# A change to a kernel

A Trainium2 kernel in Tile. Each change is traced through the code before it is run; then its result is given, and at the end why.

## The inputs

From the reference program:

~~~python
kernel_name = 'mk_adaln_attn_ffn_d1_seqx_r4_c9ca4f'
~~~

The reference program's inputs, by name, type and shape:

~~~text
x: float32 [4, 512, 512]
fside_BxSxS_0: float32 [4, 512, 512]
cond_512: float32 [4, 128]
L0_cond_w: float32 [512]
L0_cond_u: float32 [512]
L0_attn_ln1_g: float32 [512]
L0_attn_ln1_b: float32 [512]
L0_attn_ln2_g: float32 [512]
L0_attn_ln2_b: float32 [512]
L0_attn_tm_w: float32 [512]
L0_attn_tm_u: float32 [512]
L0_attn_tm_mu_r: float32 [512]
L0_attn_tm_mu_k: float32 [512]
L0_attn_tm_mu_v: float32 [512]
L0_attn_tm_Wr: float32 [512, 512]
L0_attn_tm_Wk: float32 [512, 512]
L0_attn_tm_Wv: float32 [512, 512]
L0_attn_tm_Wout: float32 [512, 512]
L0_attn_cm_mu_r: float32 [512]
L0_attn_cm_mu_k: float32 [512]
L0_attn_cm_Wr: float32 [512, 512]
L0_attn_cm_Wk: float32 [512, 512]
L0_attn_cm_Wv: float32 [512, 512]
L0_cond2_w: float32 [512]
L0_cond2_u: float32 [512]
L0_ffn_gate_w: float32 [32, 512]
L0_ffn_gate_bias: float32 [32]
L0_ffn_fc1_w: float32 [256, 512]
L0_ffn_fc2_w: float32 [512, 256]
L0_ffn_w1: float32 [32, 256, 256]
L0_ffn_w2: float32 [32, 256, 256]
L0_ffn_shared_up_w: float32 [1024, 512]
L0_ffn_shared_down_w: float32 [512, 1024]
~~~

## The kernel

This version passes the check below. Parts that the changes do not touch are left out, as marked.

~~~python
import math
from contextlib import ExitStack
import concourse.bass as bass
import concourse.tile as tile
from concourse import mybir
from concourse._compat import with_exitstack
from concourse.masks import make_identity, make_upper_triangular
F32 = mybir.dt.float32
AF = mybir.ActivationFunctionType
ALU = mybir.AluOpType
AX = mybir.AxisListType
P = 128
B = 4
T = 512
C = 512
NC = C // P
E = 32
G = 4
EG = E // G
NT = T // P
BIG = 3.0e38
K = 8
NI = B * NT
ROWS = B * T
REGION = ROWS + P
PAIRS = 80
MIXED = 16
WIDTH = 256 + E + 1
SUMS = 4
EXP30 = math.exp(30.0)
UNIT = NC * T
VECS = [
    "L0_cond_w", "L0_cond_u", "L0_cond2_w", "L0_cond2_u",
    "L0_attn_ln1_g", "L0_attn_ln1_b", "L0_attn_ln2_g", "L0_attn_ln2_b", "L0_attn_tm_u",
    "L0_attn_tm_mu_r", "L0_attn_tm_mu_k", "L0_attn_tm_mu_v", "L0_attn_cm_mu_r", "L0_attn_cm_mu_k",
]
@with_exitstack
def model_kernel(ctx: ExitStack, tc: tile.TileContext, a: dict, out: bass.AP):
    nc = tc.nc
    const = ctx.enter_context(tc.tile_pool(name="const", bufs=1))
    keep = ctx.enter_context(tc.tile_pool(name="keep", bufs=1))
    dram = ctx.enter_context(tc.tile_pool(name="dram", bufs=1, space=bass.MemoryType.DRAM))
    big = keep.tile([P, 16 * UNIT], F32, tag="big", name="big")
    def views(first, n, count):
        o = first * UNIT
        return [big[:, o + i * n : o + (i + 1) * n] for i in range(count)]
    class Ring:
        def __init__(self, all_views):
            self.all, self.i = all_views, -1
        def __call__(self):
            self.i += 1
            return self.all[self.i % len(self.all)]
    def chunked(v, n=NC):
        return v.rearrange("p (c t) -> p c t", c=n)
    done = [None]
    def product(dst, lhs, rhs, n):
        for k in range(n):
            done[0] = nc.tensor.matmul(dst, lhsT=lhs(k), rhs=rhs(k), start=(k == 0), stop=(k == n - 1))
    ab = ctx.enter_context(ExitStack())
    psum = ab.enter_context(tc.tile_pool(name="psum", bufs=4, space=bass.MemoryType.PSUM))
    cpool = ab.enter_context(tc.tile_pool(name="cpool", bufs=1))
    bp = ab.enter_context(tc.tile_pool(name="bpool", bufs=1))
    def acc_tile():
        return psum.tile([P, 2, T], F32, tag="ps", name="ps")
    used = 0
    def ring(n, count, chunks=None):
        nonlocal used
        vs = [big[:, used + i * n : used + (i + 1) * n] for i in range(count)]
        used += n * count
        return Ring([chunked(v, chunks) for v in vs] if chunks else vs)
    y_ring = ring(UNIT, 3, NC)
    w_ring = ring(UNIT, 3, NC)
    m_ring = ring(UNIT, 3, NC)
    d_ring = ring(UNIT, 2, NC)
    g_ring = ring(UNIT, 1, NC)
    r_ring = ring(2 * T, 2, 2)
    h_ring = ring(UNIT, 1, NC)
    z_ring = ring(UNIT, 1, NC)
    z_ring.all.append(cpool.tile([P, NC, T], F32, tag="z", name="z"))
    step_rings = {"fnum": ring(T, 2), "euv": ring(T, 1)}
    assert used <= 16 * UNIT
    lat_ring = Ring([cpool.tile([P, NT, WIDTH], F32, tag=f"lat{i}", name="lat") for i in range(2)])
    side = cpool.tile([P, 10 * T], F32, tag="side", name="side")
# ... lines 84 to 87 left out
    step_rings["k"].all += ring(T, 1).all
    assert used <= 16 * UNIT
    zero = z_ring.all[0].rearrange("p c t -> p (c t)")
    z_again = {0: y_ring.all[1], 1: y_ring.all[2], 2: y_ring.all[1]}
    sh_own = bp.tile([P, NC, T], F32, tag="sh", name="sh")
    shs = [[sh_own, chunked(views(13, UNIT, 1)[0])], [sh_own, chunked(side[:, :UNIT])]]
    halves_at = [views(9, 2 * T, 4), views(9, 2 * T, 1) + [side[:, UNIT + i * 2 * T : UNIT + (i + 1) * 2 * T] for i in range(3)]]
    bases = [[[chunked(v, 2) for v in vs[:2]], [chunked(v, 2) for v in vs[2:]]] for vs in halves_at]
    ET = mybir.EngineType
    written = ctx.enter_context(ExitStack())
    written.enter_context(tc.manual_schedule(engines={ET.PE, ET.SP, ET.DVE, ET.Activation}))
    first_k = step_rings["k"]()
    nc.sync.dma_start(first_k, a["side"][0, 0])
    vec = const.tile([P, len(VECS) * NC], F32, tag="vec", name="vec")
    nc.sync.dma_start(vec, a["vecs"])
    temb = const.tile([B, P], F32, tag="temb", name="temb")
    nc.sync.dma_start(temb, a["cond"])
    first_y = y_ring()
    for h in range(2):
        nc.sync.dma_start(
            first_y[:, 2 * h : 2 * h + 2, :], a["x"][0, 2 * h : 2 * h + 2].rearrange("c p t -> p c t")
        )
    ones = const.tile([P, P], F32, tag="ones", name="ones")
    nc.vector.memset(ones, 1.0)
    ident = const.tile([P, P], F32, tag="ident", name="ident")
    make_identity(nc, ident)
    def exps():
        nc.scalar.preload_act_table_set("natural_log_exp_and_others")
    exps()
    def col(name, c):
        i = VECS.index(name) * NC + c
        return vec[:, i : i + 1]
    def cols(name):
        i = VECS.index(name) * NC
        return vec[:, i : i + NC]
    ews = {}
    for cond in ("L0_cond", "L0_cond2"):
        ew = ews[cond] = const.tile([P, NC], F32, tag=cond + "ew", name="ew")
        nc.scalar.activation(ew, cols(cond + "_w"), AF.Exp)
        nc.scalar.activation(ew, ew, AF.Exp, scale=-1.0)
    tm_ub = const.tile([P, NC], F32, tag="tm_ub", name="tm_ub")
    nc.gpsimd.tensor_scalar(tm_ub, cols("L0_attn_tm_u"), math.log(1e8), None, ALU.add)
    own_g, prior_g, own_b = {}, {}, {}
    for which, mus in (("ln1", ("tm_mu_k", "tm_mu_v", "tm_mu_r")), ("ln2", ("cm_mu_k", "cm_mu_r"))):
        for mu in mus:
            own_g[mu] = const.tile([P, NC], F32, tag=mu + "g", name="own_g")
            prior_g[mu] = const.tile([P, NC], F32, tag=mu + "p", name="prior_g")
            own_b[mu] = const.tile([P, NC], F32, tag=mu + "b", name="own_b")
            m, g, b = (cols("L0_attn_" + n) for n in (mu, which + "_g", which + "_b"))
            nc.gpsimd.tensor_tensor(own_g[mu], m, g, ALU.mult)
            nc.gpsimd.tensor_tensor(own_b[mu], m, b, ALU.mult)
            nc.gpsimd.tensor_scalar(prior_g[mu], m, -1.0, 1.0, ALU.mult, ALU.add)
            nc.gpsimd.tensor_tensor(prior_g[mu], prior_g[mu], g, ALU.mult)
    def time_factor():
        tsum = const.tile([B, 1], F32, tag="tsum", name="tsum")
        nc.vector.tensor_reduce(tsum, temb, axis=AX.X, op=ALU.add)
        diagonal = const.tile([B, B], F32, tag="diagonal", name="diagonal")
        nc.vector.tensor_scalar(diagonal, ident[:B, :B], tsum, None, ALU.mult)
        ps = acc_tile()
        nc.tensor.matmul(ps[:, 0, :B], lhsT=ones[:B, :], rhs=diagonal, start=True, stop=True)
        tf = const.tile([P, B], F32, tag="tf", name="tf")
        nc.scalar.activation(tf, ps[:, 0, :B], AF.Sigmoid)
        tf_decay = const.tile([P, B], F32, tag="tf_decay", name="tf_decay")
        nc.vector.tensor_scalar(tf_decay, tf, 0.5, 0.5, ALU.mult, ALU.add)
        for cond, ew in ews.items():
            dec = decays[cond] = const.tile([P, B, NC], F32, tag=cond + "decay", name="decay")
# ... lines 154 to 156 left out
            rests[cond] = const.tile([P, B, NC], F32, tag=cond + "rest", name="rest")
            less = const.tile([P, B, NC], F32, tag=cond + "less", name="less")
# ... lines 159 to 162 left out
    tf_neg = const.tile([P, B], F32, tag="tf_neg", name="tf_neg")
    eps = const.tile([P, 1], F32, tag="eps", name="eps")
    nc.vector.memset(eps, 1e-5)
    mean_w = const.tile([P, P], F32, tag="mean_w", name="mean_w")
    nc.vector.memset(mean_w, 1.0 / C)
    tiny = const.tile([P, 1], F32, tag="tiny", name="tiny")
    nc.vector.memset(tiny, 1e-30)
    before = const.tile([P, P], F32, tag="before", name="before")
    make_upper_triangular(nc, before, 1.0, diag=False)
    upto = const.tile([E, E], F32, tag="upto", name="upto")
    make_upper_triangular(nc, upto, 1.0, diag=True)
    lower = const.tile([P, G, G], F32, tag="lower", name="lower")
    nc.vector.memset(lower, 0.0)
    for g in range(1, G):
        nc.vector.memset(lower[:, g, 0:g], 1.0)
    def numbers(tag, p, n, step, base=0, pool=const):
        t = pool.tile([p, n], F32, tag=tag, name=tag)
        nc.gpsimd.iota(t, [[step, n]], base=base, channel_multiplier=0, allow_small_or_imprecise_dtypes=True)
        return t
    region = numbers("region", P, E, REGION, 1)
    token = const.tile([P, NI], F32, tag="token", name="token")
    nc.gpsimd.iota(token, [[P, NI]], base=0, channel_multiplier=1, allow_small_or_imprecise_dtypes=True)
    seen = const.tile([P, E], F32, tag="seen", name="seen")
    nc.vector.memset(seen, 0.0)
    x_dram = dram.tile([E * REGION + 3 * P, WIDTH], F32, tag="x_dram", name="x_dram")
    sum_dram = [dram.tile([ROWS + P, 256], F32, tag=f"sum{i}", name=f"sum{i}") for i in range(SUMS)]
    z_dram = [dram.tile([NC, P, T], F32, tag=f"z{b}", name=f"z{b}") for b in range(B)]
    base_dram = [dram.tile([NC, P, T], F32, tag=f"base{b}", name=f"base{b}") for b in range(B)]
    ekx_dram = [dram.tile([NC, P, 2, T], F32, tag=f"ekx{b}", name=f"ekx{b}") for b in range(B)]
    def wkv(b, cond, dst, first):
        summed = first and b == 0
        def tmp(tag):
            return step_rings[tag]()
        def load(c):
            if first and b == c == 0:
                return first_k
            k = tmp("k")
            nc.sync.dma_start(k, a["side"][b, c])
            if first:
                return k
            ekx = tmp("ekx").rearrange("p (i t) -> p i t", i=2)
            nc.sync.dma_start(ekx, ekx_dram[b][c])
            return k, ekx
        def chunk(c):
            if first:
                return ahead.pop(0), tmp("ekx").rearrange("p (i t) -> p i t", i=2)
            return ahead.pop(0)
        def exp_k(k, ekx):
            if first:
                nc.scalar.activation(ekx[:, 1, :], k, AF.Exp)
        def exp_u(c, k):
            eu = tmp("eu")
            nc.scalar.activation(eu, k, AF.Exp, bias=col(cond + "_u", c))
            return eu
        def finish():
            c, den, num, inv = behind.pop()
            nc.vector.tensor_tensor(den, den, inv, ALU.mult)
            nc.vector.scalar_tensor_tensor(num, inv, 1e8, num, ALU.min, ALU.mult)
            nc.vector.scalar_tensor_tensor(dst[:, c, :], den, -2.0, num, ALU.add, ALU.mult)
        depth = 2 if first else 1
        ahead, behind = [load(c) for c in range(depth)], []
        yield
# ... lines 225 to 227 left out
        if summed:
            time_factor()
        nc.scalar.activation(dst, dst, AF.Sigmoid)
        exps()
        yield
        for c in range(NC):
            decb = decays[cond][:, b, c : c + 1].to_broadcast([P, T])
            if c + depth < NC:
                ahead.append(load(c + depth))
            ek, ekv = ekx[:, 0, :], ekx[:, 1, :]
            if first:
                nc.vector.tensor_scalar(ek, ekv, EXP30, None, ALU.min)
                nc.vector.scalar_tensor_tensor(ekv, ekv, EXP30, k, ALU.min, ALU.mult)
                nc.sync.dma_start(ekx_dram[b][c], ekx)
            den, num = tmp("fden"), tmp("fnum")
            for f, data in ((den, ek), (num, ekv)):
# ... lines 244 to 261 left out
            if summed:
                ps = acc_tile()[:, 0, :]
                nc.tensor.matmul(ps, lhsT=ident, rhs=euv, start=True, stop=False)
                nc.tensor.matmul(ps, lhsT=ident, rhs=num, start=False, stop=True)
            else:
                ps = num
                nc.vector.tensor_tensor(num, num, euv, ALU.add)
            nc.vector.scalar_tensor_tensor(num, ps, tf_neg[:, b : b + 1], dst[:, c, :], ALU.mult, ALU.mult)
            behind.append((c, den, num, inv))
            if c + 1 < NC:
                k, ekx = next_k, next_ekx
# ... lines 273 to 277 left out
    def first_wkv(b):
        y = ys[b] = y_ring() if b else first_y
        if b:
            nc.sync.dma_start(y, a["x"][b].rearrange("c p t -> p c t"))
        yield from wkv(b, "L0_cond", y, True)
    def second_wkv(b):
        z = zs[b] = z_ring()
        nc.gpsimd.dma_start(z, base_dram[b][:, :, :].rearrange("c p t -> p c t"))
        yield from wkv(b, "L0_cond2", z, False)
        if b + 1 < B:
            nc.gpsimd.dma_start(z_dram[b][:, :, :].rearrange("c p t -> p c t"), z)
        yield
    halves = [slice(0, NC // 2), slice(NC // 2, NC)]
    def over(v):
        return v.unsqueeze(1).to_broadcast([P, NC // 2, T])
    def layernorm(src, which, *mus, lone=False):
        sq = h_ring()
        def add_up(dst, v):
            nc.vector.tensor_tensor(dst, v[:, halves[0], :], v[:, halves[1], :], ALU.add)
            nc.vector.tensor_tensor(dst[:, 0, :], dst[:, 0, :], dst[:, 1, :], ALU.add)
        def mean(i, v, n):
            product(ps[:, i, :], lambda k: mean_w, lambda k: v[:, k, :], n)
        if not lone:
            add_up(sq[:, halves[0], :], src)
            yield
        ps = acc_tile()
        mean(0, *((src, NC) if lone else (sq, 1)))
        yield
        xc = d_ring()
        for s in halves:
            nc.vector.tensor_tensor(xc[:, s, :], src[:, s, :], over(ps[:, 0, :]), ALU.subtract)
            nc.scalar.activation(sq[:, s, :], xc[:, s, :], AF.Square)
        if not lone:
            yield
            add_up(sq[:, halves[0], :], sq)
        mean(1, sq, NC if lone else 1)
        yield
        rstd = cpool.tile([P, T], F32, tag="rstd", name="rstd")
# ... lines 316 to 320 left out
        nc.vector.scalar_tensor_tensor(rstd, step, 1.5, rstd, ALU.add, ALU.mult)
        for s in halves:
            nc.vector.tensor_tensor(xc[:, s, :], xc[:, s, :], over(rstd), ALU.mult)
        yield
        ms = []
        for mu in mus:
            m = m_ring()
            nc.scalar.copy(m[:, :, 0], own_b[mu])
            for c in range(NC):
                nc.scalar.activation(
# ... lines 331 to 335 left out
                )
            ms.append(m)
            yield
        return ms
# ... lines 340 to 344 left out
    def load_weights():
        name = next(coming, None)
        if name:
            here.append((name, w_ring()))
            nc.sync.dma_start(here[-1][1], a[name])
    def dense(name, m):
        while len(here) < 3:
# ... lines 352 to 357 left out
        got = []
        for s in halves:
            ps = acc_tile()
            for k in range(NC):
                for i in range(2):
# ... lines 363 to 366 left out
                    )
            got.append((s, ps))
            yield
        return got
# ... lines 371 to 374 left out
        for s, ps in (yield from dense("tm_Wk", mk)):
# ... lines 376 to 380 left out
        for s, ps in (yield from dense("tm_Wv", mv)):
            nc.vector.tensor_tensor(g[:, s, :], g[:, s, :], ps, ALU.mult)
        yield
        for s, ps in (yield from dense("tm_Wr", mr)):
# ... lines 385 to 389 left out
        for s, ps in (yield from dense("tm_Wout", g)):
# ... lines 391 to 394 left out
    def add_to_base(b, v):
        nc.gpsimd.dma_start(base_dram[b][:, :, :].rearrange("c p t -> p c t"), v, accum_op=ALU.add)
# ... lines 397 to 399 left out
        for s, ps in (yield from dense("cm_Wr", mr)):
# ... lines 401 to 404 left out
        for s, ps in (yield from dense("cm_Wk", mk)):
# ... lines 406 to 408 left out
        for s, ps in (yield from dense("cm_Wv", k2)):
# ... lines 410 to 413 left out
    fg = bp.tile([P, NC, 256 + E], F32, tag="fg", name="fg")
    gate_b = const.tile([P, E], F32, tag="gate_b", name="gate_b")
    def load_router():
        nc.sync.dma_start(fg[:, :, :256], a["fc1"])
        nc.sync.dma_start(fg[:, :, 256:], a["gate_w"])
        nc.sync.dma_start(gate_b, a["gate_b"].to_broadcast([P, E]))
    def small(tag, shape, dtype=F32, bufs=1):
        return bp.tile([P, *shape], dtype, tag=tag, name=tag, bufs=bufs)
    def route(b):
# ... lines 423 to 425 left out
        for t in range(0, NT, 2):
# ... lines 427 to 430 left out
            nc.scalar.activation(score[:, t : t + 2, :], ps[:, :, 256 : 256 + E], AF.Sigmoid)
            nc.scalar.copy(lats[:, t : t + 2, :256], ps[:, :, :256])
        sb = small("sb", [NT * G, EG])
        nc.vector.tensor_tensor(
# ... lines 435 to 443 left out
        )
        other = gs.unsqueeze(2).to_broadcast([P, NT, G, G])
        own = gs.unsqueeze(3).to_broadcast([P, NT, G, G])
        ahead = small("ahead", [NT, G, G])
        equal = small("equal", [NT, G, G])
        nc.vector.tensor_tensor(ahead, other, own, ALU.is_gt)
        nc.vector.tensor_tensor(equal, other, own, ALU.is_equal)
        nc.vector.tensor_tensor(
            equal, equal, lower.unsqueeze(1).to_broadcast([P, NT, G, G]), ALU.mult
# ... lines 453 to 458 left out
        on = small("on", [NT * G])
# ... lines 460 to 475 left out
        prior = small("prior", [NT, E])
        for t in range(NT):
            last = seen if t == 0 else prior[:, t - 1, :]
            nc.vector.tensor_copy(prior[:, t, :], seen) if t == 0 else nc.vector.tensor_tensor(
                prior[:, t, :], last, mask[:, t - 1, :], ALU.add
            )
# ... lines 482 to 491 left out
        ps = acc_tile()
        flat = ps[:, 0, : NT * E]
        nc.tensor.matmul(
            flat, lhsT=before, rhs=mask.rearrange("p t e -> p (t e)"), start=True, stop=False
        )
        nc.tensor.matmul(
            flat, lhsT=ones, rhs=prior.rearrange("p t e -> p (t e)"), start=False, stop=True
        )
        rows = small("rows", [NT, E])
        nc.vector.tensor_tensor(
            rows, flat.rearrange("p (t e) -> p t e", t=NT),
            region.unsqueeze(1).to_broadcast([P, NT, E]), ALU.add,
        )
        nc.vector.tensor_tensor(rows, rows, mask, ALU.mult)
        eight = small("eight", [NT, K])
        for t in range(NT):
            nc.vector.max(out=eight[:, t, :], in_=rows[:, t, :])
        index = small("index", [NT * K], mybir.dt.uint32, bufs=2)
        nc.vector.tensor_scalar(index, eight.rearrange("p t k -> p (t k)"), -1.0, None, ALU.add)
        yield
        for t in range(NT):
            i = b * NT + t
            s = nc.gpsimd.tensor_copy(lats[:, t, 256 + E : 257 + E], token[:, i : i + 1])
            tc.add_manual_dep(
                s.ins, done[0].ins.name,
                mybir.DependencyInfo(mybir.DependencyClass.Sync, mybir.DependencyReason.DATA),
                reason="a tile's scatters at a time",
            )
            for k in range(K):
                i = t * K + k
                s = nc.gpsimd.indirect_dma_start(
                    out=x_dram[:, :],
                    out_offset=bass.IndirectOffsetOnAxis(ap=index[:, i : i + 1], axis=0),
                    in_=lats[:, t, :],
                    in_offset=None,
                    bounds_check=E * REGION - 1,
                )
                tc.declare_no_dep(s.ins, group="scatter", reason="no two write one row")
                tc.add_to_no_dep_group("scatter", s.ins)
            yield
    pieces = iter([(n, q, i) for g in range(2) for q in range(2) for n in ("up", "down") for i in range(2)])
    sw_here = []
    def shared_ahead():
        while len(sw_here) < 3:
            piece = next(pieces, None)
            if piece is None:
                break
            n, q, i = piece
            w = bp.tile([P, NC, 2 * P], F32, tag="sw", name="sw", bufs=3)
            nc.sync.dma_start(w, a[n][q][:, :, i * 2 * P : (i + 1) * 2 * P])
            sw_here.append(w)
    def shared_weights():
        shared_ahead()
        return sw_here.pop(0)
    def shared(g):
        rows = (2 * g, 2 * g + 1)
        z = []
        for b in rows:
            if b + 1 < B:
                z.append(z_again[b])
                nc.sync.dma_start(z[-1], z_dram[b][:, :, :].rearrange("c p t -> p c t"))
            else:
                z.append(zs[b])
        shared_ahead()
        yield
        sh, base = shs[g], bases[g]
        stores = []
        def store():
            for i, j in stores:
                engine = nc.scalar if g and j else nc.sync
                engine.dma_start(base_dram[rows[i]][halves[j]].rearrange("c p t -> p c t"), base[i][j])
            stores.clear()
        for q in range(2):
            for s in halves:
                w = shared_weights()
                for i in range(2):
# ... lines 568 to 572 left out
                yield
            for j, s in enumerate(halves):
                w = shared_weights()
                if q == 0:
                    for i in range(2):
                        nc.sync.dma_start(base[i][j], base_dram[rows[i]][s].rearrange("c p t -> p c t"))
                for i in range(2):
                    ps = acc_tile()
                    for f in range(2):
                        product(ps[:, f, :], lambda k: w[:, k, f * P : (f + 1) * P], lambda k: sh[i][:, k, :], NC)
                    nc.vector.tensor_tensor(base[i][j], base[i][j], ps, ALU.add)
                store()
                if q == 1:
                    stores += [(0, j), (1, j)]
                yield
        store()
    def load_experts(unit):
        v = big[:, unit * UNIT : (unit + 1) * UNIT].rearrange("p (e w n) -> p e w n", e=2, w=2)
        for i, n in enumerate(("w1", "w2")):
            nc.sync.dma_start(v[:, :, i, :], a[n][2 * unit : 2 * unit + 2].rearrange("e p k c -> p e (k c)"))
    def clear_tails():
        zeros = bp.tile([P, WIDTH], F32, tag="zeros", name="zeros")
        nc.vector.memset(zeros, 0.0)
        nc.gpsimd.iota(
            zeros[:, 256 + E : 257 + E], [[0, 1]], base=ROWS, channel_multiplier=1,
            allow_small_or_imprecise_dtypes=True,
        )
        for i in range(3):
            if i < 2:
                spare = x_dram[E * REGION : E * REGION + 2 * P, :].rearrange("(p j) n -> j p n", j=2)[i]
            else:
                spare = x_dram[E * REGION + 2 * P :, :]
            s = nc.gpsimd.dma_start(spare, zeros)
            tc.declare_no_dep(s.ins, group="scatter", reason="no two write one row")
            tc.add_to_no_dep_group("scatter", s.ins)
        yield
        ps = acc_tile()
        nc.tensor.matmul(ps[:1, 0, :E], lhsT=ones[:, 0:1], rhs=seen, start=True, stop=True)
        tail = bp.tile([1, E], F32, tag="tail", name="tail")
        nc.vector.tensor_tensor(tail, ps[:1, 0, :E], region[:1, :], ALU.add)
        ends = bp.tile([1, E], mybir.dt.int32, tag="ends", name="ends")
        nc.vector.tensor_scalar(ends, tail, -1.0, None, ALU.add)
        yield
        for e in range(E):
            _, (row,) = nc.values_load_multi_w_load_instructions(
                ends[0:1, e : e + 1], engines=[mybir.EngineType.SP], min_val=0, max_val=E * REGION,
                skip_runtime_bounds_check_because="a region has room for every row and a slot's tail",
            )
            s = nc.sync.dma_start(x_dram[bass.ds(row, P), :], zeros)
            tc.declare_no_dep(s.ins, group="scatter", reason="no two write one row but with zeros")
            tc.add_to_no_dep_group("scatter", s.ins)
            if e % 4 == 3:
                yield
    def slot_table():
        single_no = numbers("single_no", E, 2 * MIXED, 1, pool=bp)
        pair_no = numbers("pair_no", E, PAIRS, 1, pool=bp)
        pair_row = numbers("pair_row", 1, PAIRS, 2 * P, pool=bp)
        full = numbers("full", E, ROWS // P, P, pool=bp)
        evens = numbers("evens", E, MIXED, 2, pool=bp)
        ps = acc_tile()
        nc.tensor.matmul(ps[:E, 0, 0:1], lhsT=seen, rhs=ones[:, 0:1], start=True, stop=True)
        count = bp.tile([E, 1], F32, tag="count", name="count")
        nc.vector.tensor_copy(count, ps[:E, 0, 0:1])
        filled = bp.tile([E, ROWS // P], F32, tag="filled", name="filled")
        nc.vector.tensor_scalar(filled, full, count, None, ALU.is_lt)
        kinds = bp.tile([E, 2], F32, tag="kinds", name="kinds")
        halves_of = filled.rearrange("e (n i) -> e i n", i=2)
        tiles = bp.tile([E, 2], F32, tag="tiles", name="tiles")
# ... lines 641 to 643 left out
        room = bp.tile([E, 1], F32, tag="room", name="room")
        nc.vector.tensor_scalar(room, kinds[:, 1:2], -2.0 * P, float(REGION), ALU.mult, ALU.add)
        behind = bp.tile([E, 1], F32, tag="behind", name="behind")
        nc.vector.tensor_scalar(behind, kinds[:, 1:2], 2.0 * P, None, ALU.mult)
        yield
        ps = acc_tile()
        nc.tensor.matmul(ps[:E, 0, 0:2], lhsT=upto, rhs=kinds, start=True, stop=True)
        nc.tensor.matmul(ps[:E, 1, 0:1], lhsT=ones[:E, :E], rhs=kinds[:, 0:1], start=True, stop=True)
        end = bp.tile([E, 3], F32, tag="end", name="end")
        nc.vector.tensor_copy(end[:, 0:2], ps[:E, 0, 0:2])
        nc.vector.tensor_copy(end[:, 2:3], ps[:E, 1, 0:1])
        mixed = bp.tile([E, MIXED], F32, tag="mixed", name="mixed")
        nc.vector.tensor_scalar(mixed, evens, end[:, 2:3], None, ALU.is_lt)
        first = bp.tile([E, 1], F32, tag="first", name="first")
        nc.vector.tensor_reduce(first, mixed, axis=AX.X, op=ALU.add)
        nc.vector.tensor_tensor(end[:, 1:2], end[:, 1:2], first, ALU.add)
        past = bp.tile([E, PAIRS], F32, tag="past", name="past")
        nc.vector.tensor_scalar(past, pair_no, end[:, 1:2], None, ALU.is_ge)
        past_1 = bp.tile([E, 2 * MIXED], F32, tag="past_1", name="past_1")
        nc.vector.tensor_scalar(past_1, single_no, end[:, 0:1], None, ALU.is_ge)
        begin = bp.tile([E, 1], F32, tag="begin", name="begin")
        nc.vector.tensor_tensor(begin, end[:, 0:1], kinds[:, 0:1], ALU.subtract)
        own_1 = bp.tile([E, 2 * MIXED], F32, tag="own_1", name="own_1")
        nc.vector.scalar_tensor_tensor(own_1, single_no, begin, past_1, ALU.is_ge, ALU.subtract)
        yield
        ps = acc_tile()
        nc.tensor.matmul(ps[:1, 0, :PAIRS], lhsT=ones[:E, 0:1], rhs=past, start=True, stop=True)
        nc.tensor.matmul(ps[:1, 0, P : P + PAIRS], lhsT=room, rhs=past, start=True, stop=True)
        nc.tensor.matmul(ps[:1, 1, : 2 * MIXED], lhsT=ones[:E, 0:1], rhs=past_1, start=True, stop=True)
        nc.tensor.matmul(ps[:1, 1, P : P + 2 * MIXED], lhsT=behind, rhs=own_1, start=True, stop=True)
        expert = bp.tile([1, PAIRS], F32, tag="expert", name="expert")
        nc.vector.tensor_scalar(expert, ps[:1, 0, :PAIRS], float(E - 1), None, ALU.min)
        row = bp.tile([1, PAIRS], F32, tag="row", name="row")
        nc.vector.tensor_scalar(first[:1, :], first[:1, :], -2.0 * P, None, ALU.mult)
        nc.vector.scalar_tensor_tensor(row, pair_row, first[:1, :], ps[:1, 0, P : P + PAIRS], ALU.add, ALU.add)
        nc.vector.tensor_scalar(row, row, float(E * REGION), None, ALU.min)
        expert_1 = bp.tile([1, MIXED, 2], F32, tag="expert_1", name="expert_1")
        row_1 = bp.tile([1, MIXED, 2], F32, tag="row_1", name="row_1")
        flat = lambda v: v.rearrange("o n i -> o (n i)")
        nc.vector.tensor_copy(flat(expert_1), ps[:1, 1, : 2 * MIXED])
        nc.vector.scalar_tensor_tensor(
            flat(row_1), flat(expert_1), float(REGION), ps[:1, 1, P : P + 2 * MIXED], ALU.mult, ALU.add
        )
        spare_1 = bp.tile([1, MIXED, 2], F32, tag="spare_1", name="spare_1")
# ... lines 688 to 690 left out
        for i in range(2):
            for got, of_pair, off in ((expert_1, expert, 0.0), (row_1, row, float(i * P))):
                g, pair = got[:, :, i], of_pair[:, :MIXED]
                nc.vector.scalar_tensor_tensor(g, g, -off, pair, ALU.add, ALU.subtract)
                nc.vector.tensor_tensor(g, g, mixed[:1, :], ALU.mult)
                nc.vector.scalar_tensor_tensor(g, g, off, pair, ALU.add, ALU.add)
        for (w, c, x), e, r in ((where, expert, row), (where_1, flat(expert_1), flat(row_1))):
            nc.vector.tensor_scalar(w, e, float(UNIT // 2), None, ALU.mult)
            nc.vector.tensor_scalar(c, e, 256.0, None, ALU.add)
            nc.vector.tensor_copy(x, r)
    def tables(n, tag):
        return [const.tile([1, n], mybir.dt.int32, tag=tag + i, name=tag + i) for i in "wcx"]
    where, where_1 = tables(PAIRS, "where_"), tables(2 * MIXED, "single_")
    W1 = {b: first_wkv(b) for b in range(B)}
    W2 = {b: second_wkv(b) for b in range(B)}
    TM = {b: time_mix(b) for b in range(B)}
    CM = {b: channel_mix(b) for b in range(B)}
    R = {b: route(b) for b in range(B)}
    S = {g: shared(g) for g in range(2)}
    def run(*steps):
        for g in steps:
            next(g, None)
    def clear_sum(i, j):
        s = sum_dram[i]
        if j < 2:
            nc.sync.dma_start(s[j * ROWS // 2 : (j + 1) * ROWS // 2, :].rearrange("(p r) n -> p (r n)", p=P), zero)
        else:
            nc.sync.dma_start(s[ROWS:, :], zero[:, :256])
    sums = iter([(i, j) for j in range(3) for i in range(SUMS)])
    def begin_base(b):
        nc.sync.dma_start(base_dram[b][:, :, :], a["x"][b])
    w1, w2, t, c, r, sh = W1, W2, TM, CM, R, S
    nc.gpsimd.memset(zero, 0.0)
    run(*[w1[0]] * 7, w1[1], w1[0], w1[0], w1[0], w1[1], w1[0])
    for _ in range(3):
        load_weights()
    begin_base(0)
    run(t[0], w1[1], t[0], w1[1], t[0], t[0], t[0], t[0], t[0], t[0])
    run(w1[1], w1[1], t[0], t[0], t[0])
    run(w1[1], w1[1], t[0], t[0], t[0])
    run(w1[1], w1[2], w1[1], w1[1])
    begin_base(1)
    run(t[1], t[0], t[0], t[1], t[0], w1[2], w1[2], w1[2], t[1], t[1], t[0], t[1], t[1], t[0])
    c3 = c[B - 1]
    def together(t, c, then, *fill):
        left = list(fill)
        def f(n):
            for _ in range(n):
                run(*left.pop(0))
                part = next(sums, None)
                if part:
                    clear_sum(*part)
# ... lines 743 to 759 left out
        if then is not c3:
# ... lines 761 to 766 left out
            run(then, then, then, then, c, c)
        else:
            f(2)
            run(c, t, then, then, c, then, t)
# ... lines 771 to 799 left out
        def piece(g, *steps):
            run(sh[g], *steps)
            load_experts(next(units))
# ... lines 803 to 826 left out
    with (
        tc.tile_pool(name="epool", bufs=2, reuse_waits="tile") as ep,
    ):
        slot_psum = ExitStack()
        eps_ = slot_psum.enter_context(
            tc.tile_pool(name="epsum", bufs=2, space=bass.MemoryType.PSUM, reuse_waits="tile")
        )
        def table(t, at, n, engine, most):
            _, got = nc.values_load_multi_w_load_instructions(
                t[0:1, at : at + n], engines=[engine], min_val=0, max_val=most,
                skip_runtime_bounds_check_because="the table is clamped when it is made",
            )
            return got
        def of_pair(which, i, engine, most):
            if i < MIXED:
                return table(where_1[which], 2 * i, 2, engine, most)
            return table(where[which], i, 1, engine, most) * 2
        def fetch(i):
            xg = ep.tile([P, 2, WIDTH], F32, tag="xg", name="xg", bufs=6)
            rows = of_pair(2, i, ET.SP, E * REGION)
            if i < MIXED:
                for j, row in enumerate(rows):
                    nc.sync.dma_start(xg[:, j, :], x_dram[bass.ds(row, P), :])
            else:
                nc.sync.dma_start(xg, x_dram[bass.ds(rows[0], 2 * P), :].rearrange("(p j) n -> p j n", j=2))
            return xg
        def tile4(tag, shape, bufs=2):
            return ep.tile([P, *shape], F32, tag=tag, name=tag, bufs=bufs)
        def turn(src, tag):
            ps = eps_.tile([P, 2, 2, P], F32, tag=tag, name=tag)
            for j in range(2):
                for k in range(2):
                    nc.tensor.transpose(ps[:, k, j, :], src[:, j, k * P : (k + 1) * P], ident)
            return ps
        def weights(at, of, k):
            return big[:, bass.ds(at + (of * 2 + k) * 256, 256)]
        def rows_times(src, at, of, tag):
            ps = eps_.tile([P, 2, 256], F32, tag=tag, name=tag)
            for j in range(2):
                for k in range(2):
                    nc.tensor.matmul(
                        ps[:, j, :], lhsT=src[:, k, j, :], rhs=weights(at[j], of, k),
                        start=(k == 0), stop=(k == 1),
                    )
            return ps
        def inner(src, w):
            ps = eps_.tile([P, 2, 2, P], F32, tag="h_ps", name="h_ps")
            for m in range(2):
                for k in range(2):
                    nc.tensor.matmul(
                        ps[:, m, :, :], lhsT=w[:, k, m * P : (m + 1) * P], rhs=src[:, k, :, :],
                        start=(k == 0), stop=(k == 1),
                    )
            return ps
        def slots(i, xg):
            ps = turn(xg, "xt_ps")
            xt = tile4("xt", [2, 2, P])
            if i < MIXED:
                nc.vector.tensor_copy(xt, ps)
            else:
                nc.scalar.copy(xt, ps)
                w1 = tile4("w1", [2, 256])
                o = of_pair(0, i, ET.Activation, (E - 1) * (UNIT // 2))[0]
                nc.scalar.copy(w1.rearrange("p k n -> p (k n)"), big[:, bass.ds(o, 512)])
            yield
            at = of_pair(0, i, ET.PE, (E - 1) * (UNIT // 2))
            h = tile4("ht", [2, 2, P])
            if i < MIXED:
                ps = rows_times(xt, at, 0, "h_ps")
                r = tile4("hr", [2, 256])
                nc.scalar.activation(r, ps, AF.Relu)
                yield
                ps = turn(r, "ht_ps")
                nc.scalar.activation(h, ps, AF.Square)
            else:
                ps = inner(xt, w1)
                r = tile4("hr", [2, 256])
                nc.scalar.activation(r, ps.rearrange("p m j r -> p m (j r)"), AF.Relu)
                yield
                nc.vector.tensor_tensor(h.rearrange("p m j r -> p m (j r)"), r, r, ALU.mult)
            yield
            ps = rows_times(h, at, 1, "y_ps")
            y = tile4("yo", [2, 256], bufs=6)
            index = ep.tile([P, 2], mybir.dt.uint32, tag="index", name="index", bufs=9)
            nc.vector.tensor_copy(index, xg[:, :, 256 + E])
            for j, column in enumerate(of_pair(1, i, ET.DVE, 256 + E - 1)):
                nc.vector.tensor_scalar(y[:, j, :], ps[:, j, :], xg[:, j, bass.ds(column, 1)], None, ALU.mult)
                nc.gpsimd.indirect_dma_start(
                    out=sum_dram[(2 * i + j) % SUMS][:, :],
                    out_offset=bass.IndirectOffsetOnAxis(ap=index[:, j : j + 1], axis=0),
                    in_=y[:, j, :], in_offset=None,
                    bounds_check=ROWS + P - 1, compute_op=ALU.add,
                )
            yield
        live = []
        with tc.manual_schedule(engines={ET.DVE}):
            for i in range(PAIRS + 3):
                if i < PAIRS:
                    live.append(slots(i, fetch(i)))
                for s in live:
                    next(s, None)
                if len(live) > 3:
                    live.pop(0)
        slot_psum.close()
        fc2 = tile4("fc2", [2, C], bufs=1)
        nc.sync.dma_start(fc2, a["fc2"])
        base = []
        for b in range(B):
            base.append(tile4(f"base{b}", [NC, T], bufs=1) if b + 1 < B else chunked(views(13, UNIT, 1)[0]))
            if b + 1 < B:
                nc.sync.dma_start(base[b], base_dram[b][:, :, :].rearrange("c p t -> p c t"))
        got = Ring([v.rearrange("p (t n) -> p t n", t=NT) for v in views(1, NT * 256, 4 * SUMS)])
        lat_t = Ring([chunked(v, 2) for v in views(10, 2 * T, 2)])
        res_ring = Ring([chunked(v, 2) for v in views(11, 2 * T, 4)])
        with tc.tile_pool(name="fpsum", bufs=2, space=bass.MemoryType.PSUM, reuse_waits="tile") as fps:
            for b in range(B):
                parts = []
                for s in sum_dram:
                    g = got()
                    nc.sync.dma_start(g, s[b * T : (b + 1) * T, :].rearrange("(t p) n -> p t n", p=P))
                    parts.append(g)
                if b + 1 == B:
                    nc.sync.dma_start(base[b], base_dram[b][:, :, :].rearrange("c p t -> p c t"))
                while len(parts) > 1:
                    for i in range(len(parts) // 2):
                        nc.vector.tensor_tensor(parts[i], parts[i], parts.pop(), ALU.add)
                ps = fps.tile([P, 2, T], F32, tag="lt", name="lt")
                for t in range(NT):
                    for k in range(2):
                        nc.tensor.transpose(
                            ps[:, k, t * P : (t + 1) * P], parts[0][:, t, k * P : (k + 1) * P], ident
                        )
                yl = lat_t()
                nc.scalar.copy(yl, ps)
                for j in range(2):
                    ps = fps.tile([P, 2, T], F32, tag="ps", name="ps")
                    for i in range(2):
                        o = (2 * j + i) * P
                        product(ps[:, i, :], lambda k: fc2[:, k, o : o + P], lambda k: yl[:, k, :], 2)
                    res = res_ring()
                    nc.vector.tensor_tensor(res, base[b][:, 2 * j : 2 * j + 2, :], ps, ALU.add)
                    nc.sync.dma_start(out[b, 2 * j : 2 * j + 2].rearrange("c p t -> p c t"), res)
def kernel(**inputs):
    import numpy as np
    import concourse.bacc as bacc
    from concourse.bass_utils import run_bass_kernel_spmd
    inp = {k: np.asarray(v) for k, v in inputs.items()}
    def chunks(m):
        return m.reshape(-1, P, m.shape[-1]).transpose(1, 0, 2)
    arrays = {
        "x": inp["x"].transpose(0, 2, 1).reshape(B, NC, P, T),
        "side": inp["fside_BxSxS_0"].transpose(0, 2, 1).reshape(B, NC, P, T),
        "cond": inp["cond_512"],
        "vecs": np.concatenate([inp[n].reshape(NC, P).T for n in VECS], axis=1),
        "gate_w": chunks(inp["L0_ffn_gate_w"].T),
        "gate_b": inp["L0_ffn_gate_bias"].reshape(1, E),
        "up": np.stack([chunks(m.T) for m in np.split(inp["L0_ffn_shared_up_w"], 2, axis=0)]),
        "down": np.stack([chunks(m.T) for m in np.split(inp["L0_ffn_shared_down_w"], 2, axis=1)]),
        "fc1": chunks(inp["L0_ffn_fc1_w"].T),
        "fc2": chunks(inp["L0_ffn_fc2_w"].T),
        "w1": inp["L0_ffn_w1"].transpose(0, 2, 1).reshape(E, 2, P, 256).transpose(0, 2, 1, 3),
        "w2": inp["L0_ffn_w2"].transpose(0, 2, 1).reshape(E, 2, P, 256).transpose(0, 2, 1, 3),
    }
    for n in ("tm_Wr", "tm_Wk", "tm_Wv", "tm_Wout", "cm_Wr", "cm_Wk", "cm_Wv"):
        arrays[n] = chunks(inp["L0_attn_" + n].T)
    nc = bacc.Bacc("TRN2", target_bir_lowering=False, num_devices=1)
    feed, args = {}, {}
    for n, v in arrays.items():
        feed[f"in_{n}"] = np.ascontiguousarray(v)
        args[n] = nc.dram_tensor(f"in_{n}", v.shape, mybir.dt.from_np(v.dtype), kind="ExternalInput").ap()
    out = nc.dram_tensor("out_0", (B, NC, P, T), F32, kind="ExternalOutput").ap()
    with tile.TileContext(nc) as tc:
        model_kernel(tc, args, out)
    r = run_bass_kernel_spmd(nc, [feed], core_ids=[0])
    got = r.results[0]["out_0"]
    return np.ascontiguousarray(got.reshape(B, C, T).transpose(0, 2, 1))
~~~

## The check

Each version is built for the chip and then run in the instruction-level simulator with its race detector on. The run must end, and the outputs must be finite and agree with the reference within bounds. A version can fail by a data race, a semaphore race, a deadlock, NaN or inf, wrong values, a read of memory that it has not written, or a refusal by the build. The simulator fills memory that was never written with NaN and refuses most reads of bytes that still belong to an earlier tile. Tile gives a tile its slot at its first write; tiles of one tag take their slots in the order in which the code first writes them, while other ready work may be reordered; a deadlock over slots is found when the kernel is built. The race detector takes semaphore waits and drains, with what follows from them, as order. Queue order serves between TensorE's matmuls and transposes, except in the row-tile case below; on another engine it does not order a compute instruction's write after an earlier compute instruction's read, whatever the distance. It also counts as data races, when nothing orders them, two engines on one PSUM bank and 32-partition quadrant, reads included; two matmuls from different row tiles of one tiling mode into one bank and quadrant; and two Pool instructions in which different Q7 cores both read or both write the same 16 partitions, the cores being counted from each operand's start partition. A wait on an engine's compute instruction covers its earlier compute instructions. Most reads of SBUF or PSUM bytes last written under another tensor's name are refused, padding included.

## Change 1, to the kernel above

~~~diff
--- before.py
+++ after.py
@@ -26,7 +26,7 @@
 PAIRS = 80
 MIXED = 16
 WIDTH = 256 + E + 1
-SUMS = 4
+SUMS = 3
 EXP30 = math.exp(30.0)
 UNIT = NC * T
 VECS = [
@@ -185,7 +185,7 @@
     seen = const.tile([P, E], F32, tag="seen", name="seen")
     nc.vector.memset(seen, 0.0)
     x_dram = dram.tile([E * REGION + 3 * P, WIDTH], F32, tag="x_dram", name="x_dram")
-    sum_dram = [dram.tile([ROWS + P, 256], F32, tag=f"sum{i}", name=f"sum{i}") for i in range(SUMS)]
+    sum_dram = [dram.tile([ROWS + 2 * P, 256], F32, tag=f"sum{i}", name=f"sum{i}") for i in range(SUMS)]
     z_dram = [dram.tile([NC, P, T], F32, tag=f"z{b}", name=f"z{b}") for b in range(B)]
     base_dram = [dram.tile([NC, P, T], F32, tag=f"base{b}", name=f"base{b}") for b in range(B)]
     ekx_dram = [dram.tile([NC, P, 2, T], F32, tag=f"ekx{b}", name=f"ekx{b}") for b in range(B)]
@@ -597,14 +597,22 @@
             zeros[:, 256 + E : 257 + E], [[0, 1]], base=ROWS, channel_multiplier=1,
             allow_small_or_imprecise_dtypes=True,
         )
+        other = bp.tile([P, 1], F32, tag="other", name="other")
+        nc.gpsimd.iota(
+            other, [[0, 1]], base=ROWS + P, channel_multiplier=1, allow_small_or_imprecise_dtypes=True,
+        )
         for i in range(3):
             if i < 2:
                 spare = x_dram[E * REGION : E * REGION + 2 * P, :].rearrange("(p j) n -> j p n", j=2)[i]
             else:
                 spare = x_dram[E * REGION + 2 * P :, :]
-            s = nc.gpsimd.dma_start(spare, zeros)
-            tc.declare_no_dep(s.ins, group="scatter", reason="no two write one row")
-            tc.add_to_no_dep_group("scatter", s.ins)
+            parts = [(spare, zeros)]
+            if i == 1:
+                parts = [(spare[:, : 256 + E], zeros[:, : 256 + E]), (spare[:, 256 + E :], other)]
+            for dst, src in parts:
+                s = nc.gpsimd.dma_start(dst, src)
+                tc.declare_no_dep(s.ins, group="scatter", reason="no two write one row")
+                tc.add_to_no_dep_group("scatter", s.ins)
         yield
         ps = acc_tile()
         nc.tensor.matmul(ps[:1, 0, :E], lhsT=ones[:, 0:1], rhs=seen, start=True, stop=True)
@@ -715,7 +723,7 @@
         if j < 2:
             nc.sync.dma_start(s[j * ROWS // 2 : (j + 1) * ROWS // 2, :].rearrange("(p r) n -> p (r n)", p=P), zero)
         else:
-            nc.sync.dma_start(s[ROWS:, :], zero[:, :256])
+            nc.sync.dma_start(s[ROWS:, :].rearrange("(p r) n -> p (r n)", p=P), zero[:, :512])
     sums = iter([(i, j) for j in range(3) for i in range(SUMS)])
     def begin_base(b):
         nc.sync.dma_start(base_dram[b][:, :, :], a["x"][b])
@@ -911,12 +919,15 @@
             nc.vector.tensor_copy(index, xg[:, :, 256 + E])
             for j, column in enumerate(of_pair(1, i, ET.DVE, 256 + E - 1)):
                 nc.vector.tensor_scalar(y[:, j, :], ps[:, j, :], xg[:, j, bass.ds(column, 1)], None, ALU.mult)
-                nc.gpsimd.indirect_dma_start(
-                    out=sum_dram[(2 * i + j) % SUMS][:, :],
+                s = nc.gpsimd.indirect_dma_start(
+                    out=sum_dram[(2 * i + j if i < MIXED else i) % SUMS][:, :],
                     out_offset=bass.IndirectOffsetOnAxis(ap=index[:, j : j + 1], axis=0),
                     in_=y[:, j, :], in_offset=None,
-                    bounds_check=ROWS + P - 1, compute_op=ALU.add,
+                    bounds_check=ROWS + 2 * P - 1, compute_op=ALU.add,
                 )
+                if i >= MIXED:
+                    tc.declare_no_dep(s.ins, group=f"pair{i}", reason="rows of one expert")
+                    tc.add_to_no_dep_group(f"pair{i}", s.ins)
             yield
         live = []
         with tc.manual_schedule(engines={ET.DVE}):
@@ -932,9 +943,13 @@
         nc.sync.dma_start(fc2, a["fc2"])
         base = []
         for b in range(B):
-            base.append(tile4(f"base{b}", [NC, T], bufs=1) if b + 1 < B else chunked(views(13, UNIT, 1)[0]))
-            if b + 1 < B:
-                nc.sync.dma_start(base[b], base_dram[b][:, :, :].rearrange("c p t -> p c t"))
+            base.append([
+                tile4(f"base{b}{j}", [2, T], bufs=1) if (b, j) < (B - 1, 1) else chunked(views(13, 2 * T, 1)[0], 2)
+                for j in range(2)
+            ])
+            for j, s in enumerate(halves):
+                if (b, j) < (B - 1, 1):
+                    nc.sync.dma_start(base[b][j], base_dram[b][s].rearrange("c p t -> p c t"))
         got = Ring([v.rearrange("p (t n) -> p t n", t=NT) for v in views(1, NT * 256, 4 * SUMS)])
         lat_t = Ring([chunked(v, 2) for v in views(10, 2 * T, 2)])
         res_ring = Ring([chunked(v, 2) for v in views(11, 2 * T, 4)])
@@ -943,10 +958,10 @@
                 parts = []
                 for s in sum_dram:
                     g = got()
-                    nc.sync.dma_start(g, s[b * T : (b + 1) * T, :].rearrange("(t p) n -> p t n", p=P))
+                    nc.sync.dma_start(g, s[b * T : (b + 1) * T, :].rearrange("(p t) n -> p t n", t=NT))
                     parts.append(g)
                 if b + 1 == B:
-                    nc.sync.dma_start(base[b], base_dram[b][:, :, :].rearrange("c p t -> p c t"))
+                    nc.sync.dma_start(base[b][1], base_dram[b][halves[1]].rearrange("c p t -> p c t"))
                 while len(parts) > 1:
                     for i in range(len(parts) // 2):
                         nc.vector.tensor_tensor(parts[i], parts[i], parts.pop(), ALU.add)
@@ -957,14 +972,16 @@
                             ps[:, k, t * P : (t + 1) * P], parts[0][:, t, k * P : (k + 1) * P], ident
                         )
                 yl = lat_t()
-                nc.scalar.copy(yl, ps)
+                nc.scalar.copy(
+                    yl.rearrange("q k (p t) -> q k t p", t=NT), ps.rearrange("q k (t p) -> q k t p", t=NT)
+                )
                 for j in range(2):
                     ps = fps.tile([P, 2, T], F32, tag="ps", name="ps")
                     for i in range(2):
                         o = (2 * j + i) * P
                         product(ps[:, i, :], lambda k: fc2[:, k, o : o + P], lambda k: yl[:, k, :], 2)
                     res = res_ring()
-                    nc.vector.tensor_tensor(res, base[b][:, 2 * j : 2 * j + 2, :], ps, ALU.add)
+                    nc.vector.tensor_tensor(res, base[b][j], ps, ALU.add)
                     nc.sync.dma_start(out[b, 2 * j : 2 * j + 2].rearrange("c p t -> p c t"), res)
 def kernel(**inputs):
     import numpy as np
~~~

### Trace

1. The hunks in order.
- `SUMS = 3`: the length of `sum_dram`, the `sums` iterator, the modulus of the scatter table, and the `got` ring (16 views to 12).
- `sum_dram` grows from 2176 to 2304 rows.
- `clear_tails`: new tile `other` [P,1] in `bpool`, filled by iota from ROWS+P. The write of the second spare set is split into columns 0..287 and column 288.
- `clear_sum` j=2 clears 256 rows from `zero[:, :512]`.
- `slots`: the table index is `i % 3` for i >= 16, the bound becomes 2303, and the two scatters of a pair form a no-dependency group.
- `base` is split into halves: seven tiles in `epool` and one half unit of `big`.
- The sum load changes to "(p t)", the copy into `yl` permutes columns, and the last add uses `base[b][j]`.

2. Clears. `sums` yields (0,0),(1,0),(2,0),(0,1),...,(2,2), nine pieces instead of twelve. For j=0,1 the slices are 1024 rows, r=8, 8*256 = 2048 columns, equal to `zero`. For j=2, rows 2048..2303 give 256 rows, r=2, 512 columns, matching `zero[:, :512]`. Part of `together` is left out, but each `f` trip takes at most one piece, so nine are used up no later than twelve were. The later reuse of the bytes of `zero` as a z tile comes no sooner relative to the clears.

3. Spare rows of `x_dram`. WIDTH is 289 and 256+E is 288. For i=1, `spare[:, :288]` gets zeros and `spare[:, 288:]`, shape [P,1], gets `other`. Together all 289 columns are written. The row number goes up to 2048+128+127 = 2303, within both the table and `bounds_check`. Is `other` written before the DMA reads it? The iota on the Pool engine writes it and is not in group "scatter", so the edge from iota to DMA stays. The two column writes do not overlap, so leaving out the edge between them costs nothing.

4. Do the two scatters of one pair name distinct rows? For i >= 16, `fetch` takes 256 consecutive rows with j interleaved. For a real pair these are rows of one expert, and `max` chose each expert at most once per token, so token numbers differ. Padding: `zeros` puts ROWS+0..127 in the 128 rows after the count. `behind` places the single tile at pairs*256. Lines 641 to 643, which fill `kinds`, are left out; the printed `filled`, `halves_of` and `room` fit pairs counted by their second tile, hence fewer than 128 padding rows in any pair. Those are consecutive and distinct.

5. Pairs past the last expert. `row` = 256*(i - first - pairs) + E*REGION, clamped to E*REGION. Even rows carry ROWS+p for j=0, odd rows ROWS+P+p for j=1. With the old contents both would have been ROWS+p in one table, unordered; the new column is exactly what keeps 2048..2175 and 2176..2303 apart. The 256 feature columns and the weights remain zero, so what is added is zero.

6. Mixed slots. i=0 uses tables 0 and 1, i=1 uses 2 and 0, i=15 uses 30%3=0 and 1. The halves go to different tables and keep their dependencies. A spare tile of 128 contiguous rows still names `ROWS + p`, unique within one DMA. The Trainium skill's DMA page requires unique indices within one indirect accumulate; this holds here.

7. Order between groups. i=16 uses table 1, i=17 table 2, i=18 table 0, i=19 table 1 again. `pair19` is another group than `pair16`, so its accumulates must wait for both DMAs of pair 16. Can the second member hide the first? The same two calls on `x_dram` serve hundreds of scatters whose reader, `fetch`, is outside the group and needs every one; a group keeps all its members visible to an outsider. For the second member's own wait on pair 16: the first member waits for it on the same Pool sequencer. A wait holds the issuing sequencer, and j=1 is likely issued after j=0, being written after it with its `y[:, 1, :]` made by a later DVE operation, though `manual_schedule` lists only DVE here and Tile may reorder ready work on Pool. Should the edge be recorded for both, nothing more is needed. Some doubt remains over how history is kept inside the tracker, but no printed line shows a loss.

8. The readers at the end. `s[b*T:(b+1)*T]` lies outside every group and waits for all writers of that table. Three loads for each b, 12 over four b, equal the 12 views of `got`: elements 2048..14335, units 1 to 6. `lat_t` is unit 10, `res_ring` units 11 and 12, and the remaining base half is the first half of unit 13. No overlap. Reduction with three parts: `len//2` = 1, part 0 += part 2; then length 2, part 0 += part 1. All three are counted.

9. Permutation. Partition p holds tokens 4p+t. The transpose puts slice t at PSUM columns t*128+p. The copy maps (t p) to (p t), so column 4p+t of `yl` receives token 4p+t. Check t=3, p=127: PSUM 511 to column 511; t=1, p=0: PSUM 128 to column 1. The output has a partition and three free dimensions, k stride 512, t stride 1, p stride 4, legal for ScalarE. All PSUM banks are the same as before.

10. Base halves. `(b, j) < (3, 1)` is true for b=0..2 and for (3,0): seven tiles. (3,1) is loaded when b+1==B, before its add. Shapes [P,2,512] match `ps` and `res`. Loads of `base_dram[b][s]` follow their writers by tracked dependencies, and the write into unit 13 follows the expert reads of `big`.

11. Space, since the pool grows 4096 bytes. With 32-byte padding: `xg` 6*2336 = 14016; `xt`, `w1`, `ht`, `hr` 16384; `yo` 12288; `index` 288; `fc2` 4096; bases 7*4096 = 28672. Sum 75744. `big` is 131072. Constants: `vec` 224; `temb`, `ones`, `ident`, `mean_w`, `before` 2560; fifteen mixing vectors 480; `ew` twice and `tm_ub` 96; `tsum`, `diagonal`, `tf`, `tf_decay` 128; decay, rest, less 384; `tf_neg`, `eps`, `tiny` 96; `upto`, `lower`, `region`, `token`, `seen`, `gate_b` 640; tables 960+384. Sum 5952. Total 212768 against about 212,800, leaving only a few dozen bytes. This supposes that `cpool` and `bpool` are closed by then, in an unprinted line. It fits, narrowly; a few builder constants or unseen `const` tiles could consume the margin. An eighth half tile would not fit, which explains the half left in `big`. `other` adds 32 bytes to `bpool`, whose total cannot be formed.

12. Weighing. No fault is established. The riskiest new access is the unordered pair of accumulates into one table; the write `(spare[:, 256 + E :], other)` keeps their rows apart for spare pairs, and one expert's rows are distinct otherwise. Second is the SBUF total with only a few dozen bytes left, where a refusal by the build would come first if it came. The forecast is that the version passes.

Verdict before the run: it passes the check (chance of passing: 80 in 100).

### Result

The version passed the check.

## Why change 1 passed

A near version failed with a data race:

~~~text
RaceCondition: Single-core race (core 0)
READ(sum2_169) without proper synchronization with prior op WRITE(sum2_169) that updates DMASW6_49 to 592, but this READ only waited on DMASW6_49 >= 576. Both are SDMA packets (numbered per (queue, engine) ring, over the whole run, in the order their producers registered them): prior is packet #294 on SWDGE queue 0 (qPoolDynamic) engine 0; current is packet #295 on SWDGE queue 0 (qPoolDynamic) engine 0: same ring (engine 0), but no packet from #294 up to (not including) #295 carries DMB, and a bit on the later packet itself orders nothing before it. Remedy: DMB on the earlier packet (or one be [cut]
[cut]
~~~

From that version to this one:

~~~diff
--- before.py
+++ after.py
@@ -186,5 +186,5 @@
     nc.vector.memset(seen, 0.0)
     x_dram = dram.tile([E * REGION + 3 * P, WIDTH], F32, tag="x_dram", name="x_dram")
-    sum_dram = [dram.tile([ROWS + P, 256], F32, tag=f"sum{i}", name=f"sum{i}") for i in range(SUMS)]
+    sum_dram = [dram.tile([ROWS + 2 * P, 256], F32, tag=f"sum{i}", name=f"sum{i}") for i in range(SUMS)]
     z_dram = [dram.tile([NC, P, T], F32, tag=f"z{b}", name=f"z{b}") for b in range(B)]
     base_dram = [dram.tile([NC, P, T], F32, tag=f"base{b}", name=f"base{b}") for b in range(B)]
@@ -598,4 +598,8 @@
             allow_small_or_imprecise_dtypes=True,
         )
+        other = bp.tile([P, 1], F32, tag="other", name="other")
+        nc.gpsimd.iota(
+            other, [[0, 1]], base=ROWS + P, channel_multiplier=1, allow_small_or_imprecise_dtypes=True,
+        )
         for i in range(3):
             if i < 2:
@@ -603,7 +607,11 @@
             else:
                 spare = x_dram[E * REGION + 2 * P :, :]
-            s = nc.gpsimd.dma_start(spare, zeros)
-            tc.declare_no_dep(s.ins, group="scatter", reason="no two write one row")
-            tc.add_to_no_dep_group("scatter", s.ins)
+            parts = [(spare, zeros)]
+            if i == 1:
+                parts = [(spare[:, : 256 + E], zeros[:, : 256 + E]), (spare[:, 256 + E :], other)]
+            for dst, src in parts:
+                s = nc.gpsimd.dma_start(dst, src)
+                tc.declare_no_dep(s.ins, group="scatter", reason="no two write one row")
+                tc.add_to_no_dep_group("scatter", s.ins)
         yield
         ps = acc_tile()
@@ -716,5 +724,5 @@
             nc.sync.dma_start(s[j * ROWS // 2 : (j + 1) * ROWS // 2, :].rearrange("(p r) n -> p (r n)", p=P), zero)
         else:
-            nc.sync.dma_start(s[ROWS:, :], zero[:, :256])
+            nc.sync.dma_start(s[ROWS:, :].rearrange("(p r) n -> p (r n)", p=P), zero[:, :512])
     sums = iter([(i, j) for j in range(3) for i in range(SUMS)])
     def begin_base(b):
@@ -916,5 +924,5 @@
                     out_offset=bass.IndirectOffsetOnAxis(ap=index[:, j : j + 1], axis=0),
                     in_=y[:, j, :], in_offset=None,
-                    bounds_check=ROWS + P - 1, compute_op=ALU.add,
+                    bounds_check=ROWS + 2 * P - 1, compute_op=ALU.add,
                 )
                 if i >= MIXED:
~~~

It could most easily have broken at the two accumulating scatters of one pair. For `i >= MIXED`, both go to `sum_dram[i % 3]`, and `declare_no_dep` drops the wait between them, so only disjoint row numbers keep them safe. Real pairs hold one expert's tokens plus fewer than 128 padding rows (`kinds` itself is left out). A pair past the last expert is clamped to `E * REGION`. Its odd rows now get `other`, 2176..2303, against 2048..2175 in the even rows.

The near version has the same group, but all spare rows held `ROWS + p`. Both halves of a spare pair then accumulated into the same rows of one table. Its message names `sum2`, adjacent packets #294 and #295 on one Pool ring, and a wait for 576 where 592 was due. The gap of 16 is one DMA. The pair of instructions is not named; likely they are the two halves of a spare pair with `i % 3 == 2`.

The rule is in the message: the same ring does not order a read after a write. The Trainium skill's DMA page agrees, and requires a semaphore wait between accumulates on the same bytes. The taller table, the 256-row clear and the bound of 2303 make the new rows legal and written. On a chip (not run) the near collision would add zeros to rows no output reads.

The trace in hindsight. The forecast was right. Step 5 decided it: it named the exact collision that the near version reports, and step 3 showed the column that removes it. A slip, in step 7: "hundreds of scatters" is 128 (16 token tiles times 8); with the 32 tail stores and 4 spare writes the group has 164 members. The argument does not depend on it. The recount of step 11 gives 212768 bytes and a few dozen left, as written.

Step 4 rested on the left-out `kinds` lines, step 11 on an unprinted closing of `cpool` and `bpool`, and step 7 on a guess about how the tracker keeps history. The pass settles for the checker that no needed wait between pair groups was lost and that the tiles fit.

To carry over. When a change drops the dependency between two accumulating scatters into one table, check that their row numbers are disjoint for the padding and spare slots too, not only for real data, and that any rows added for this are cleared and within the bound.
